# A change to a kernel

A Trainium2 kernel in raw Bass. Each change is traced through the code before it is run; then its result is given, and at the end why.

## The inputs

From the reference program:

~~~python
kernel_name = 'mk_xattn_ffn_d1_seqx_r8_4c5127'
~~~

The reference program's inputs, by name, type and shape:

~~~text
x: float32 [32, 64, 256]
ctx_2048: float32 [32, 64, 256]
L0_xattn_ln_w: float32 [256]
L0_xattn_ln_b: float32 [256]
L0_xattn_wq: float32 [2048, 256]
L0_xattn_wq_scale: float32 []
L0_xattn_q_in_scale: float32 [256]
L0_xattn_wqx: float32 [2048, 256]
L0_xattn_wqx_scale: float32 []
L0_xattn_qx_in_scale: float32 [256]
L0_xattn_wk: float32 [1024, 256]
L0_xattn_wk_scale: float32 []
L0_xattn_k_in_scale: float32 [256]
L0_xattn_wv: float32 [1024, 256]
L0_xattn_wv_scale: float32 []
L0_xattn_v_in_scale: float32 [256]
L0_xattn_w_kv_x: float32 [2048, 256]
L0_xattn_qln_w: float32 [128]
L0_xattn_qln_b: float32 [128]
L0_xattn_kln_w: float32 [128]
L0_xattn_kln_b: float32 [128]
L0_xattn_qxln_w: float32 [128]
L0_xattn_qxln_b: float32 [128]
L0_xattn_kxln_w: float32 [128]
L0_xattn_kxln_b: float32 [128]
L0_xattn_wproj: float32 [256, 4096]
L0_xattn_proj_w_scale: float32 []
L0_xattn_proj_in_scale: float32 []
L0_xattn_proj_smooth: float32 [4096]
L0_ffn_router_w: float32 [256, 8]
L0_ffn_w1: float32 [8, 256, 1024]
L0_ffn_w2: float32 [8, 512, 256]
L0_ffn_w_gate: float32 [256, 1024]
L0_ffn_w_up: float32 [256, 1024]
L0_ffn_w_down: float32 [1024, 256]
~~~

## The kernel

This version passes the check below. Parts that the changes do not touch are left out, as marked.

~~~python
from contextlib import ExitStack
import concourse.bass as bass
from concourse import mybir
F32 = mybir.dt.float32
F16 = mybir.dt.float16
BF16 = mybir.dt.bfloat16
U16 = mybir.dt.uint16
U32 = mybir.dt.uint32
I32 = mybir.dt.int32
ALU = mybir.AluOpType
ACT = mybir.ActivationFunctionType
AX = mybir.AxisListType
RADD = bass.bass_isa.ReduceOp.add
RMAX = bass.bass_isa.ReduceOp.max
P = 128
B, S, H = 32, 64, 256
T = B * S
NT = T // P
# ... lines 19 to 22 left out
BANK = 512
# ... lines 24 to 30 left out
SCALE = float(D) ** -0.5
# ... lines 32 to 35 left out
E, F, SF = 8, 512, 1024
FK = F // P
ET = (2 * T + E * (P - 1)) // P
TURN = 4
CODE = TURN + 2
# ... lines 41 to 46 stand in the diff
AC = CA / (WTOP * XS)
YU = 1 / (CA * WTOP)
# ... lines 49 to 53 left out
JQ, JQX, JK, JV = 0, 1, 2, 3
HLN_Q, HLN_QX, HLN_K, HLN_KX = 0, 1, 2, 3
# ... lines 56 to 62 stand in the diff
        def bank(name, stack=top):
            return stack.enter_context(nc.psum_tensor(name, [P, BANK], F32))
        def sem(name):
            return top.enter_context(nc.semaphore(name))
        x_sb = sb("x_sb", [P, NT, H], F32)
        col = sb("col", [P, NCOL], F32)
        ident = sb("ident", [P, P], F32)
# ... lines 70 to 78 stand in the diff
        ve3 = sb("ve3", [P, NT], F32)
        rs3 = sb("rs3", [P, NT], F32)
        EARLY = 12
        def moments(dve, tiles):
            for t in tiles:
                dve.bn_aggr(mv3[:, t, :], st3[:, t, :]).then_inc(s["mv3_done"], 1)
        def rstd3(pool, n, tiles):
            a, b = tiles.start, tiles.stop
            pool.wait_ge(s["mv3_done"], b)
            pool.tensor_scalar(ve3[:, a:b], mv3[:, a:b, 1], EPS, None, ALU.add).then_inc(s["ve3"], 1)
            pool.wait_ge(s["ve3"], n + 1)
            pool.tensor_tensor(rs3[:, a:b], ve3[:, a:b], neghalf[:, a:b], ALU.pow).then_inc(s["rs3"], 1)
        attn = top.enter_context(ExitStack())
        xq_all = sb("xq", [P, KT, 4, T], F16, attn)
        xq = [xq_all[:, :, j, :] for j in range(4)]
        w_hi = sb("w_hi", [P, KT, NG * BANK], F16, attn)
        w_lo = sb("w_lo", [P, KT, NG * BANK], F16, attn)
        ctxh = sb("ctxh", [P, KT, T], F16, attn)
        ctxl = sb("ctxl", [P, KT, T], F16, attn)
        wproj = sb("wproj", [P, KP, H], F16, attn)
        unit = sb("unit", [P, 5], F32, attn)
# ... lines 100 to 106 stand in the diff
                 "ctxh_done xh_done lnt_done raw_done proj_done norm_done tev_done sub_done sc_done pn_done "
                 "ptev_done pt_done cev_done pv_done catq_done x1_done po_done ssq_done sq_done exp_done rs_done "
                 "mx_done sum_done rc_done clip_done pool_var pool_ve pool_pw ve3 rs3 rw_in zero_set xbuf_zero "
                 "iota_done a_done ones_set before_set mv3_done n3_done xT_done t3_done router_done both_done "
# ... lines 111 to 120 stand in the diff
        def flat(ap):
            return ap.rearrange("p a b -> p (a b)")
        def row(ap, i):
            return flat(ap[:, bass.ds(i, 1), :])
        with ExitStack() as ph:
            cmat = sb("cmat", [P, P], F32, ph)
            ones = sb("ones", [P, P], F32, ph)
            cmat16 = sb("cmat16", [P, P], F16, ph)
            w16 = [sb(f"w16_{m}", [P, HC, H], F16, ph) for m in range(4)]
# ... lines 130 to 154 left out
            block = ph.enter_context(nc.Block())
# ... lines 156 to 165 left out
            def _(sp):
                sp.dma_start(col[:, :], cols).then_inc(s["cols_in"], 16)
                for c in range(4):
                    sp.dma_start(x_sb[:, 4 * c:4 * c + 4, :], x_t[:, 4 * c:4 * c + 4, :]).then_inc(s[f"x_in{c}"], 16)
                sp.wait_ge(s["w16_in1"], 16)
                sp.dma_start(cstage[:, :].rearrange("p (k t) -> p k t", k=KT), ctxT.rearrange("(k p) t -> p k t", p=P))\
                    .then_inc(s["ctx_in"], 16)
                for g in (2, 3):
                    for m in (0, 3):
                        n = wide_index(g, m)
                        sp.dma_start(w32[n][:, :, :], group_rows(g, m)).then_inc(s[f"w32_in{n}"], 16)
            @block.gpsimd
            def _(pool):
                pool.memset(cmat[:, :], -1.0 / D)
                pool.memset(ident[:, :], 0.0).then_inc(s["consts"], 1)
                pool.wait_ge(s["consts"], 1)
                pool.affine_select(out=ident[:, :], in_=ident[:, :], compare_op=ALU.not_equal, fill=1.0, base=0,
                                   pattern=[[-1, P]], channel_multiplier=1)
                pool.affine_select(out=cmat[:, :], in_=cmat[:, :], compare_op=ALU.not_equal, fill=1.0 - 1.0 / D, base=0,
                                   pattern=[[-1, P]], channel_multiplier=1).then_inc(s["consts"], 1)
                pool.memset(ones[:, :], 1.0)
                pool.memset(epsc[:, :], EPS)
                pool.memset(neghalf[:, :], -0.5).then_inc(s["consts"], 1)
                def load16(g, m):
                    pool.dma_start(w16[m][:, :, :], group_rows(g, m)).then_inc(s[f"w16_in{m}"], 16)
                for m in range(4):
                    load16(0, m)
                pool.wait_ge(s["consts"], 3)
                for c in range(NGRP):
                    at = slice(4 * c, 4 * c + 4)
                    pool.wait_ge(s["mv_done"], 4 * c + 4)
                    pool.tensor_scalar(var12[:, at], mv[:, at, 1], 1.0 + EPS, EPS * EPS, ALU.mult, ALU.add)\
                        .then_inc(s["ln_step"], 1)
                    pool.wait_ge(s["ln_step"], c + 1)
                    pool.tensor_tensor(rstd12[:, at], var12[:, at], neghalf[:, at], ALU.pow).then_inc(s["rstd_done"], 1)
                for g in range(1, NGRP):
                    for m in range(4):
                        if not wide(g, m):
                            pool.wait_ge(s["wc_done"], 4 * (g - 1) + m + 1)
                            load16(g, m)
                pool.dma_start(wproj[:, :, :], wprojT.rearrange("p (k n) -> p k n", n=H)).then_inc(s["wproj_in"], 16)
                pool.wait_ge(s["wproj_in"], 16)
            @block.vector
            def _(dve):
# ... lines 210 to 217 left out
                dve.tensor_reduce(ssum[:, :], inssq[:, :, :], axis=AX.X, op=ALU.add).then_inc(s["ssum_done"], 1)
# ... lines 219 to 248 left out
                def statistics(c):
                    dve.wait_ge(s[f"x_in{c}"], 16)
                    for t in range(4 * c, 4 * c + 4):
                        dve.bn_stats(st3[:, t, :], x_sb[:, t, :]).then_inc(s["st_done"], 1)
# ... lines 253 to 270 left out
                def quantize(g, k):
# ... lines 272 to 278 left out
                    dve.tensor_scalar(bits, bits, MAGIC, MAGIC, ALU.add, ALU.subtract).then_inc(s["xq_done"], 1)
# ... lines 280 to 327 left out
            def _(pe):
                def group(g, m):
                    if wide(g, m):
                        n = wide_index(g, m)
                        w, mat = w32[n], (ident if m == 3 else cmat)
                        pe.wait_ge(s[f"w32_in{n}"], 16)
                    else:
                        w, mat = w16[m], (ident16 if m == 3 else cmat16)
                        pe.wait_ge(s[f"w16_in{m}"], 16 * g + 16)
                    after(pe, "wlo_done", 4 * g + m - 1)
                    for k in range(KT):
                        for hd in range(HC):
                            last = pe.matmul(b_w[m % 2][k][:, hd * D:(hd + 1) * D], w[:, hd, k * P:(k + 1) * P], mat[:, :],
                                             start=True, stop=True)
                    last.then_inc(s["wc_done"], 1)
                def transposes(g):
                    pe.wait_ge(s["n2_done"], 4 * g + 4)
                    for k in range(KT):
                        after(pe, "lnt_done", 2 * (g - 1) + k + 1)
                        for t in range(4):
                            last = pe.transpose(tr[k][:, t * P:(t + 1) * P], n2[:, t, k * P:(k + 1) * P], ident[:, :])
                        last.then_inc(s["tr_done"], 1)
                pe.wait_ge(s["consts"], 3)
                pe.wait_ge(s["ssum_done"], 2)
                pe.matmul(b_sum[:, 0:4], ones[:, :], ssum[:, :], start=True, stop=True).then_inc(s["stot_done"], 1)
                pe.wait_ge(s["mats16"], 2)
                for g in range(NGRP):
                    group(g, 0)
                    group(g, 1)
                    transposes(g)
                    group(g, 2)
                    group(g, 3)
                    if g == 0:
                        pe.wait_ge(s["csum_done"], 1)
                        pe.matmul(b_sum[:, 4:6], ones[:, :], csum[:, :], start=True, stop=True).then_inc(s["ctot_done"], 1)
            @block.scalar
            def _(act):
# ... lines 365 to 373 left out
                def high(g, m):
                    gi = group_of(g, m)
                    act.wait_ge(s["wc_done"], 4 * g + m + 1)
                    for k in range(KT):
                        last = act.activation(w_hi[:, k, bass.ts(gi, BANK)], b_w[m % 2][k][:, :], ACT.Copy,
                                              scale=wscale[:, k, bass.ds(gi, 1)])
# ... lines 380 to 406 left out
        with ExitStack() as ph:
# ... lines 408 to 416 left out
            qT = sb("qT", [P, 2, GU * 2, HPG * S], F32, ph)
            v = sb("v", [P, 4, GU, D], F32, ph)
            prob = sb("prob", [P, 2, GU * 2, S], F32, ph)
            mx = sb("mx", [P, 2, GU * 2], F32, ph)
            sm = sb("sm", [P, 2, GU * 2], F32, ph)
            rc = sb("rc", [P, 2, GU * 2], F32, ph)
# ... lines 423 to 429 stand in the diff
            b_pt = bank("b_pt", ph)
# ... lines 431 to 433 left out
            block = ph.enter_context(nc.Block())
            def wide(ap, n):
                return ap.unsqueeze(2).to_broadcast([P, ap.shape[1], n])
            def run_slots(eng, steps, before_tail=None):
                def slot(i, r):
# ... lines 439 to 442 left out
                for N in range(-3, 4):
                    slot(N // 4, N % 4)
                with eng.Fori(1, NT - 1) as i:
                    for r in range(4):
                        slot(i, r)
                if before_tail is not None:
                    before_tail()
                for N in range(4 * (NT - 1), 4 * NT + 2):
# ... lines 451 to 457 stand in the diff
                    after(sp, "wsq_done", n)
                    sp.dma_start(nst[:, :], ffw[n, :, :]).then_inc(s["nst_in"], 16)
                sp.wait_ge(s["xbuf_zero"], 16 * ET)
            def pe_project(c):
                def step(pe, i, r):
                    n, kind, u = 4 * (4 * i + r) + c, r // 2, r % 2
                    after(pe, "raw_done", n - 1)
                    o = b_pj[c % 2][:, :]
                    at = (8 * kind + (u, 2 + 2 * u, 3 + 2 * u, 6 + u)[c]) * BANK
                    if kind == 1 and c in (0, 3):
# ... lines 468 to 491 left out
            def pe_scores(pe, i, r):
                N = 4 * i + r
# ... lines 494 to 500 left out
            def pe_probT(pe, i, r):
                N = 4 * i + r
# ... lines 503 to 507 left out
            def pe_values(pe, i, r):
                N = 4 * i + r
# ... lines 510 to 526 left out
            def act_raw(c):
                def step(act, i, r):
                    N = 4 * i + r
                    act.wait_ge(s["proj_done"], 4 * N + c + 1)
                    bk = b_pj[c % 2][:, :]
                    if c < NN:
# ... lines 533 to 536 left out
                        act.activation(raw[:, r % 2, c, :], bk, ACT.Copy).then_inc(s["raw_done"], 1)
                    else:
# ... lines 539 to 541 left out
                        act.activation(dst, bk, ACT.Copy, scale=unit[:, j:j + 1]).then_inc(s["raw_done"], 1)
                return step
            def act_tev(c):
                def step(act, i, r):
                    N, kind = 4 * i + r, r // 2
# ... lines 547 to 565 left out
            def act_ptev(act, i, r):
                N = 4 * i + r
                act.wait_ge(s["pt_done"], N + 1)
                after(act, "pv_done", N - 1)
                act.activation(flat(probT[:, r % 2, :, :]), b_pt[:, :], ACT.Copy).then_inc(s["ptev_done"], 1)
            def dve_squares(c):
                def step(dve, i, r):
# ... lines 573 to 575 left out
                    dve.tensor_reduce(ssq[:, r % 2, c, :], sq[:, (r * NN + c) % 2, :].rearrange("p (a b) -> p a b", b=D),
                                      axis=AX.X, op=ALU.add).then_inc(s["ssq_done"], 1)
                return step
            def dve_norm(c):
                def step(dve, i, r):
                    N = 4 * i + r
# ... lines 582 to 589 left out
            def dve_max(dve, i, r):
                N = 4 * i + r
                sc = b_sc[:, :].rearrange("p (a b) -> p a b", b=S)
                dve.wait_ge(s["sc_done"], N + 1)
                dve.tensor_reduce(mx[:, r % 2, :], sc, axis=AX.X, op=ALU.max).then_inc(s["mx_done"], 1)
            def dve_sub(dve, i, r):
                N = 4 * i + r
# ... lines 597 to 601 left out
            def dve_sum(dve, i, r):
                dve.wait_ge(s["exp_done"], 4 * i + r + 1)
                dve.tensor_reduce(sm[:, r % 2, :], prob[:, r % 2, :, :], axis=AX.X, op=ALU.add).then_inc(s["sum_done"], 1)
# ... lines 605 to 611 left out
            def dve_cat(dve, i, r):
                N = 4 * i + r
# ... lines 614 to 621 left out
            def dve_clip(dve, i, r):
                N = 4 * i + r
# ... lines 624 to 627 left out
            def dve_round(dve, i, r):
                dst = flat(catq[:, r % 2, :, :]).bitcast(U16)
                dve.wait_ge(s["clip_done"], 4 * i + r + 1)
                dve.tensor_scalar(dst, dst, MAGIC, MAGIC, ALU.add, ALU.subtract).then_inc(s["catq_done"], 1)
# ... lines 632 to 638 left out
            def dve_stats(dve, i, r):
                if r == 3:
                    dve.wait_ge(s["x1_done"], i + 1)
                    dve.bn_stats(row(st3, i), row(x_sb, i)).then_inc(s["st3_done"], 1)
            def pool_rstd(q):
                def step(pool, i, r):
                    N, kind = 4 * i + r, r // 2
# ... lines 646 to 654 left out
                    pool.tensor_tensor(vareps[:, r % 2, c, :], var[:, r % 2, c, :],
                                       epsc[:, 0:1].unsqueeze(2).to_broadcast(shape), ALU.add).then_inc(s["pool_ve"], 1)
                    pool.wait_ge(s["pool_ve"], e)
                    pool.tensor_tensor(root[:, r % 2, c, :], vareps[:, r % 2, c, :],
                                       neghalf[:, 0:1].unsqueeze(2).to_broadcast(shape), ALU.pow).then_inc(s["pool_pw"], 1)
# ... lines 660 to 666 left out
            def _(pe):
                run_slots(pe, [(1, pe_scores), (2, pe_transpose(0)), (3, pe_project(0)), (3, pe_project(1)), (2, pe_transpose(1)), (0, pe_probT), (-1, pe_values), (2, pe_transpose(2)), (3, pe_project(2)), (-2, pe_out), (3, pe_project(3))])
            @block.scalar
            def _(act):
                run_slots(act, [(2, act_tev(0)), (1, act_exp), (3, act_raw(0)), (3, act_raw(1)), (2, act_tev(1)), (0, act_ptev), (2, act_tev(2)), (0, act_weight_squares), (3, act_raw(2)), (3, act_raw(3))])
            @block.vector
            def _(dve):
                def early():
                    dve.wait_ge(s["st3_done"], EARLY)
                    moments(dve, range(EARLY))
                run_slots(dve, [(1, dve_max), (1, dve_sub), (2, dve_norm(1)), (2, dve_norm(2)), (3, dve_squares(0)), (3, dve_squares(1)), (1, dve_sum), (1, dve_recip), (1, dve_prob), (-1, dve_cat), (-1, dve_clip), (-1, dve_round), (3, dve_squares(2)), (3, dve_norm(0)), (-2, dve_residual), (-2, dve_stats)], early)
                dve.wait_ge(s["st3_done"], NT)
# ... lines 679 to 690 stand in the diff
        w1h = sb("w1h", [P, E, KT * 2 * F], F16, moe)
        w1l = sb("w1l", [P, E, KT * 2 * F], F16, moe)
# ... lines 693 to 699 stand in the diff
            NGT = T // BANK
            NF = SF // P
# ... lines 702 to 715 left out
            assert NT * E == P
            rw = sb("rw", [P, KT, E], F32, ph)
# ... lines 718 to 726 stand in the diff
            ntj = sb("ntj", [P, E], I32, ph)
            escan = [sb(f"escan{n}", [P, E], F32, ph) for n in range(4)]
            base = sb("base", [P, E], F32, ph)
            base2 = sb("base2", [P, E], F32, ph)
            posf = sb("posf", [P, 2, NT], F32, ph)
# ... lines 732 to 752 left out
            b_y = [bank(f"b_y{n}", ph) for n in range(4)]
            b_t3 = [b_g, b_u]
            b_lg, b_rank, b_tot, b_wt = b_y
            block = ph.enter_context(nc.Block())
            def run_slots3(eng, steps, between=None):
                def slot(g, f):
# ... lines 759 to 777 left out
            def expert_piece(g, f):
# ... lines 779 to 781 left out
                if m < 2:
                    at = slice(m * PIECE, (m + 1) * PIECE)
                    high, low = (w[:, bass.ds(e, 1), at].rearrange("p a b -> p (a b)") for w in (w1h, w1l))
                else:
                    high, low = row(w2h, e), row(w2l, e)
                return n, m, 16 * (2 * g + h) + 48, wsc[:, bass.ds(3 + 2 * e + m // 2, 1)], high, low
            @block.sync
            def _(sp):
                def load(n):
                    after(sp, "wl_done", n - 2)
                    sp.dma_start(stage[n % 3][:, :], ffw[n, :, :]).then_inc(s[f"wst_in{n % 3}"], 16)
# ... lines 793 to 824 stand in the diff
                dve.tensor_tensor(wjob[:, 3:NJ:2], wsum[:, 6:NPC:3], wsum[:, 7:NPC:3], ALU.add)
                dve.tensor_copy(wjob[:, 4:NJ:2], wsum[:, 8:NPC:3]).then_inc(s["wjob_done"], 1)
            def dve_scales_end(dve):
# ... lines 828 to 830 left out
                dve.tensor_scalar(wshift[:, :].bitcast(U32), whalf[:, :].bitcast(U32), 1, None, ALU.logical_shift_right)\
                    .then_inc(s["wsc_step"], 1)
                dve.wait_ge(s["wsc_step"], 2)
                dve.tensor_scalar(wroot[:, :].bitcast(U32), wshift[:, :].bitcast(U32), EXPONENT, None, ALU.bitwise_and)\
# ... lines 835 to 841 left out
            def dve_low(dve, piece):
                n, buf, came, scale, high, low = piece
# ... lines 844 to 846 left out
            def act_high(act, piece):
                n, buf, came, scale, high, low = piece
                act.wait_ge(s[f"wst_in{buf}"], came)
                act.activation(high, stage[buf][:, :], ACT.Copy, scale=scale).then_inc(s["wh_done"], 1)
            @block.tensor
            def _(pe):
# ... lines 853 to 860 left out
                pe.wait_ge(s["wjob_done"], 1)
# ... lines 862 to 876 left out
                def up(pe, g, f):
# ... lines 878 to 885 left out
                    last.then_inc(s["gu_done"], 1)
                def down(pe, g, f):
                    n = NF * g + f
                    pe.wait_ge(s["al_done"], n + 1)
                    if f == 0:
                        if isinstance(g, int) and g == 0:
                            pe.wait_ge(s["wl_done"], 6)
                            pe.wait_ge(s["counts_read"], 1)
# ... lines 894 to 901 left out
                def counts(f):
# ... lines 903 to 910 left out
            def _(act):
                for g in range(NGT):
                    act.wait_ge(s["n3_done"], 4 * g + 4)
                    act.activation(xn[:, 4 * g:4 * g + 4, 0:H], n3[g % 2], ACT.Copy, scale=XS).then_inc(s["xnh_done"], 1)
                    for k in range(KT):
                        act.wait_ge(s["t3_done"], 2 * g + k + 1)
                        act.activation(xh[:, k, g * BANK:(g + 1) * BANK], b_t3[g % 2][k][:, :], ACT.Copy, scale=XS)\
                            .then_inc(s["xh_done"], 1)
                        after(act, "router_done", g)
                        act.activation(xT[:, k, :], b_t3[g % 2][k][:, :], ACT.Copy).then_inc(s["xT_done"], 1)
                    if g == 0:
                        act.wait_ge(s["wsc_done"], 1)
                        act_high(act, shared_piece(0))
                        act_high(act, shared_piece(1))
                        act_high(act, shared_piece(2))
                    if g == 1:
                        act_high(act, shared_piece(3))
                    if g == 2:
                        act_high(act, shared_piece(4))
                        act_high(act, shared_piece(5))
                act.wait_ge(s["gap_done"], 1)
                act.activation(egap[:, :], gap[:, :], ACT.Exp).then_inc(s["egap_done"], 1)
                act.wait_ge(s["us_done"], 4)
                def gate(act, g, f):
                    n = NF * g + f
                    act.wait_ge(s["gu_done"], n + 1)
                    after(act, "a_done", n - 1)
                    act.activation(sg[f % 2][:, :], b_g[f % 2][:, :], ACT.Silu, scale=us[:, 0:1]).then_inc(s["sg_done"], 1)
                def weights(act, g, f):
                    if f % 4 < 3:
                        act_high(act, expert_piece(g, f))
                def high(act, g, f):
                    n = NF * g + f
                    act.wait_ge(s["a_done"], n + 1)
                    after(act, "ys_done", n - AB + 1)
                    act.activation(ah[f % AB][:, :], a32[f % 2][:, :], ACT.Copy).then_inc(s["ah_done"], 1)
                run_slots3(act, [(0, gate), (0, weights), (0, high)])
            @block.vector
            def _(dve):
                steps = [0]
                def link(ins):
                    steps[0] += 1
                    ins.then_inc(s["route_step"], 1)
                    dve.wait_ge(s["route_step"], steps[0])
# ... lines 955 to 968 left out
                for g in range(NGT):
                    dve.wait_ge(s["xnh_done"], g + 1)
                    dve.scalar_tensor_tensor(xn[:, 4 * g:4 * g + 4, H:2 * H], n3[g % 2], XS,
                                             xn[:, 4 * g:4 * g + 4, 0:H], ALU.mult, ALU.subtract).then_inc(s["xn_done"], 1)
# ... lines 973 to 1006 left out
                dve.tensor_tensor(both, hot[0], hot[1], ALU.add).then_inc(s["both_done"], 1)
# ... lines 1008 to 1013 left out
                def scores():
# ... lines 1015 to 1018 left out
                def counts():
                    dve.wait_ge(s["rank_done"], 1)
                    dve.tensor_copy(scan[0], b_tot[:, 0:NT * E].rearrange("p (a b) -> p a b", b=E))
                    dve.tensor_copy(rank, b_rank[:, 0:NT * E].rearrange("p (a b) -> p a b", b=E))\
                        .then_inc(s["counts_read"], 1)
                    dve.wait_ge(s["counts_read"], 1)
                def scans():
# ... lines 1026 to 1036 left out
                    link(dve.tensor_tensor(base[:, :], escan[3][:, :], escan[0][:, :], ALU.subtract))
                    link(dve.tensor_scalar(base2[:, :], base[:, :], float(P), None, ALU.mult))
                def rows():
                    link(dve.tensor_tensor(where, scan[4], scan[0], ALU.subtract))
                    link(dve.tensor_tensor(where2, where, rank, ALU.add))
                    link(dve.tensor_tensor(where3, where2, base2[:, :].unsqueeze(1).to_broadcast([P, NT, E]), ALU.add))
                    for j in range(2):
                        last = dve.tensor_tensor(picked[j], hot[j], where3, ALU.mult)
                    link(last)
# ... lines 1046 to 1056 stand in the diff
                    link(dve.tensor_tensor(past[:, :, :], iota_f[:, :].unsqueeze(2).to_broadcast([P, ET, E]),
                                           escan[3][:, :].unsqueeze(1).to_broadcast([P, ET, E]), ALU.is_ge))
                    link(dve.tensor_reduce(eidx[:, :], past[:, :, :], axis=AX.X, op=ALU.add))
                    dve.memset(eidx7[:, ET:ET + CODE], 0.0)
                    link(dve.tensor_scalar(eidx7[:, 0:ET], eidx[:, :], float(E - 1), None, ALU.min))
                    def digit(n):
                        return eidx7[:, n:n + ET:TURN]
                    link(dve.tensor_copy(codef[CODE - 1][:, :], digit(CODE - 1)))
                    for n in range(CODE - 2, -1, -1):
                        link(dve.scalar_tensor_tensor(codef[n][:, :], codef[n + 1][:, :], float(E), digit(n),
                                                      ALU.mult, ALU.add))
                    dve.tensor_copy(ecode[:, :], codef[0][:, :])
                    link(dve.tensor_tensor(ehot[:, :, :], iota_f[:, 0:E].unsqueeze(1).to_broadcast([P, ET, E]),
# ... lines 1070 to 1076 stand in the diff
                    dve.scalar_tensor_tensor(al[f % AB][:, :], a32[f % 2][:, :], 1.0, ah[f % AB][:, :],
                                             ALU.mult, ALU.subtract).then_inc(s["al_done"], 1)
                def product(dve, g, f):
                    n = NF * g + f
                    dve.wait_ge(s["sg_done"], n + 1)
                    after(dve, "al_done", n - 1)
# ... lines 1083 to 1087 left out
                def outputs(dve, g, f):
                    if f == NF - 1:
                        dve.wait_ge(s["ys_done"], NF * g + NF)
                        for t in range(4):
                            xi = row(x_sb, 4 * g + t)
                            dve.scalar_tensor_tensor(xi, b_y[t][:, 0:H], us[:, 2:3], xi, ALU.mult, ALU.add)\
# ... lines 1094 to 1096 left out
        normed.close()
        with ExitStack() as ph:
# ... lines 1099 to 1112 stand in the diff
            up1i = sb("up1i", [P, ET], F32, ph)
            up2 = sb("up2", [P, ET], F32, ph)
            ug = sb("ug", [P, ET], F32, ph)
# ... lines 1116 to 1121 stand in the diff
            b_x = ph.enter_context(nc.psum_tensor("b_x", [P, 2, 2 * H], F16))
            b_g = [bank(f"b_eg{n}", ph) for n in range(2)]
            b_u = [bank(f"b_eu{n}", ph) for n in range(2)]
            b_y = bank("b_ey", ph)
            block = ph.enter_context(nc.Block())
            x_rows = xbuf.rearrange("(t p) d -> p t d", p=P)
            def slots(eng, slot):
                for t in range(TURN):
                    slot(t, t % 2)
                with eng.Fori(1, NQT) as q:
                    for n in range(TURN):
                        slot(TURN * q + n, n % 2)
                for t in range(NQT * TURN, ET):
                    slot(t, t % 2)
            def exists(t):
                return not isinstance(t, int) or t < ET
# ... lines 1138 to 1144 stand in the diff
                        .then_inc(s["xg_in"], 16)
                sp.wait_ge(s["xg_in"], 16 * NQT)
# ... lines 1147 to 1157 stand in the diff
                def gather_T(t, n, m):
                    if m == 0:
                        pe.wait_ge(s["xg_in"], 16 * (t // TURN + 1) if isinstance(t, int) else 16 // TURN * t + 16)
                    after(pe, "gl_done", t)
                    for k in range(2 * KT):
                        last = pe.transpose(b_x[:, 0, k * P:(k + 1) * P], row(xg, t)[:, k * P:(k + 1) * P], ident16[:, :])
# ... lines 1164 to 1175 left out
                def product_T(t, n):
# ... lines 1177 to 1181 left out
                    last.then_inc(s["aT_done"], 1)
                def second(t, n, e):
                    pe.wait_ge(s["aTl_done"], t + 1)
# ... lines 1185 to 1221 left out
            def _(act):
                def high(t, n):
                    act.wait_ge(s["gT_done"], t + 1)
                    after(act, "eh_done", t - 1)
                    act.activation(gh[n][:, :], b_x[:, 0, 0:H], ACT.Copy).then_inc(s["gh_done"], 1)
                def gate(t, n):
                    act.wait_ge(s["eh_done"], t + 1)
                    act.activation(sg[n][:, :], b_g[n][:, :], ACT.Silu, scale=ug[:, bass.ds(t, 1)])\
                        .then_inc(s["esg_done"], 1)
                def split(t, n):
                    act.wait_ge(s["ea_done"], t + 1)
                    after(act, "aT_done", t - 1)
                    act.activation(ah[n][:, :], a32[n][:, :], ACT.Copy).then_inc(s["eah_done"], 1)
                def high_T(t, n):
                    act.wait_ge(s["aT_done"], t + 1)
                    after(act, "ey_done", t - 1)
# ... lines 1238 to 1244 stand in the diff
                high(1, 1)
                gate(0, 0)
                split(0, 0)
                high(2, 0)
                gate(1, 1)
                split(1, 1)
                high_T(0, 0)
                def slot(t, n):
                    if exists(t + 2):
                        gate(t + 2, n)
                    if exists(t + 3):
                        high(t + 3, 1 - n)
                    if exists(t + 2):
                        split(t + 2, n)
                    output(t, n)
                    if exists(t + 1):
                        high_T(t + 1, 1 - n)
                slots(act, slot)
            @block.vector
            def _(dve):
                for n, o in ((3, up1), (4, up2)):
                    tm = (tmp, tmp2)[n - 3]
                    pw = upow[:, n:3 + 2 * E:2].unsqueeze(1).to_broadcast([P, ET, E])
                    dve.tensor_tensor(tm[:, :, :], ehot[:, :, :], pw, ALU.mult).then_inc(s["unit_step"], 1)
                dve.wait_ge(s["unit_step"], 2)
                dve.tensor_reduce(up1[:, :], tmp[:, :, :], axis=AX.X, op=ALU.add).then_inc(s["unit_step"], 1)
                dve.tensor_reduce(up2[:, :], tmp2[:, :, :], axis=AX.X, op=ALU.add).then_inc(s["unit_step"], 1)
                dve.wait_ge(s["unit_step"], 4)
                dve.tensor_scalar(ug[:, :], up1[:, :], 1 / (WTOP * XS), None, ALU.mult)
                dve.reciprocal(up1i[:, :], up1[:, :])
                dve.tensor_tensor(uy0[:, :], up1[:, :], up1[:, :], ALU.mult).then_inc(s["unit_step"], 1)
                dve.wait_ge(s["unit_step"], 5)
                dve.tensor_scalar(uu[:, :], up1i[:, :], AC, None, ALU.mult)
                dve.scalar_tensor_tensor(uy[:, :], uy0[:, :], YU, up2[:, :], ALU.mult, ALU.mult)\
                    .then_inc(s["units_done"], 1)
                dve.wait_ge(s["units_done"], 1)
# ... lines 1281 to 1286 stand in the diff
                    dve.scalar_tensor_tensor(a32[n][:, :], b_u[n][:, :], uu[:, bass.ds(t, 1)], sg[n][:, :],
                                             ALU.mult, ALU.mult).then_inc(s["ea_done"], 1)
                def split(t, n):
                    dve.wait_ge(s["eah_done"], t + 1)
                    dve.scalar_tensor_tensor(al[n][:, :], a32[n][:, :], 1.0, ah[n][:, :], ALU.mult, ALU.subtract)\
                        .then_inc(s["eal_done"], 1)
                def low_T(t, n):
                    dve.wait_ge(s["aTh_done"], t + 1)
                    dve.tensor_copy(aTl[n][:, :], b_a[:, 1, :]).then_inc(s["aTl_done"], 1)
# ... lines 1296 to 1303 left out
                def slot(t, n):
# ... lines 1305 to 1309 left out
                        split(t + 2, n)
# ... lines 1311 to 1344 stand in the diff
    from concourse.bass_utils import run_bass_kernel_spmd as run
    def tr(a):
        return np.ascontiguousarray(np.asarray(a).T)
    def columns(name):
        return np.asarray(inputs[name]).reshape(-1, P).T
    def scalar(name):
        return np.broadcast_to(np.asarray(inputs[name]).reshape(1, 1), (P, 1))
# ... lines 1352 to 1362 left out
    arrays = {
# ... lines 1364 to 1366 left out
        "w_all": np.ascontiguousarray(w_all.reshape(-1, HC, D, H).transpose(0, 2, 1, 3)).reshape(-1, D, HC * H),
        "wprojT": np.ascontiguousarray(tr(inputs[a + "wproj"]).reshape(KP, P, H).transpose(1, 0, 2)).reshape(P, KP * H),
    }
    w1, w2, w_gate, w_up, w_down = (np.asarray(inputs["L0_ffn_" + n]) for n in ("w1", "w2", "w_gate", "w_up", "w_down"))
    def pieces(w):
        return w.reshape(-1, PIECE // w.shape[1], P, w.shape[1]).transpose(0, 2, 1, 3).reshape(-1, P, PIECE)
    experts = [part for e in range(E) for part in (pieces(w1[e]), pieces(w2[e]))]
    arrays["router_w"] = np.ascontiguousarray(inputs["L0_ffn_router_w"])
    arrays["ffw"] = np.ascontiguousarray(np.concatenate([pieces(w_gate), pieces(w_up), pieces(w_down)] + experts))
# ... lines 1376 to 1382 stand in the diff
~~~

## The check

Each version is built for the chip and then run in the instruction-level simulator with its race detector on. The run must end, and the outputs must be finite and agree with the reference within bounds. A version can fail by a data race, a semaphore race, a deadlock, NaN or inf, wrong values, a read of memory that it has not written, or a refusal by the build. The simulator fills memory that was never written with NaN and refuses most reads of bytes that still belong to an earlier tile. The race detector takes semaphore waits and drains, with what follows from them, as order. Queue order serves between TensorE's matmuls and transposes, except in the row-tile case below; on another engine it does not order a compute instruction's write after an earlier compute instruction's read, whatever the distance. It also counts as data races, when nothing orders them, two engines on one PSUM bank and 32-partition quadrant, reads included; two matmuls from different row tiles of one tiling mode into one bank and quadrant; and two Pool instructions in which different Q7 cores both read or both write the same 16 partitions, the cores being counted from each operand's start partition. A wait on an engine's compute instruction covers its earlier compute instructions. Most reads of SBUF or PSUM bytes last written under another tensor's name are refused, padding included.

## Change 1, to the kernel above

~~~diff
--- before.py
+++ after.py
@@ -41,6 +41,7 @@
 NJ = 3 + 2 * E
 PIECE = 1024
 NPC = 6 + 3 * E
+ROW = 2 * H + 4
 XS = 2.0 ** 8
 WTOP = 2.0 ** 12
 CA = 2.0 ** 5
@@ -56,7 +57,7 @@
 def build(nc, x, ctxT, cols, w_all, wprojT,
           router, ffw, out):
     x_t = x.rearrange("p (n d) -> p n d", d=H)
-    out_t = out.rearrange("p (n d) -> p n d", d=H)
+    out_t = out[0:T, :].rearrange("(n p) d -> p n d", p=P)
     with ExitStack() as top:
         def sb(name, shape, dt, stack=top):
             return stack.enter_context(nc.sbuf_tensor(name, shape, dt))
@@ -70,9 +71,7 @@
         epsc = sb("epsc", [P, 1], F32)
         neghalf = sb("neghalf", [P, NT], F32)
         ident16 = sb("ident16", [P, P], F16)
-        xbuf = nc.dram_tensor("xbuf", [ET * P, 2 * H], F16, kind="Internal").ap()
-        ybuf = nc.dram_tensor("ybuf", [2 * T + ET * P, H], F32, kind="Internal").ap()
-        home = nc.dram_tensor("home", [P * ET, 1], I32, kind="Internal").ap()
+        xbuf = nc.dram_tensor("xbuf", [ET * P, ROW], F16, kind="Internal").ap()
         wsum = sb("wsum", [P, NPC], F32)
         st3 = sb("st3", [P, NT, 6], F32)
         mv3 = sb("mv3", [P, NT, 2], F32)
@@ -100,7 +99,7 @@
         unit2 = sb("unit2", [P, 5], F32, attn)
         rsm = sb("rsm", [P, KP], F32, attn)
         cout = sb("cout", [P, 1], F32, attn)
-        names = ("spare_done spare_set goes_in xg_in aT_done aTh_done aTl_done wst_in1 wst_in0 cscaled w16_in0 "
+        names = ("spare_done share_set xg_in aT_done aTh_done aTl_done wst_in1 wst_in0 cscaled w16_in0 "
                  "w16_in1 w16_in2 w16_in3 w32_in0 w32_in1 w32_in2 w32_in3 mats16 wproj_in cols_in wc_done consts ctx_in "
                  "y_done q16_done xq_done wlo_done whi_done "
                  "small_done st_done t_done ssum_done stot_done sstep sinv_done wsq4_done csum_done ctot_done wscale_done n2_done tr_done ctx_step "
@@ -111,10 +110,9 @@
                  "rank_done xl_done gap_done egap_done route_step st3_done xn_done xnh_done scattered wl_done "
                  "wsc_step wsc_done wh_done al_done x2_done us_done sg_done ah_done ys_done "
                  "gu_done ysb_done gT_done y_out gl_done ea_done eh_done eal_done ey_done gh_done esg_done "
-                 "eah_done units_done unit_step sum_a sum_b out_done counts_read ctx_2048 pos_done wjob_done "
+                 "eah_done units_done unit_step x_out counts_read ctx_2048 pos_done wjob_done "
                  "wsq_done wtot_done nst_in wst_in2 x ln_step mv_done rstd_done x_in0 x_in1 x_in2 x_in3").split()
         s = {n: sem(n) for n in names}
-        back_in = [sem(f"back_in{c}") for c in range(NT // 2)]
         def after(eng, name, count):
             if not (isinstance(count, int) and count <= 0):
                 eng.wait_ge(s[name], count)
@@ -423,7 +421,7 @@
             probT = sb("probT", [P, 2, GU, P], F32, ph)
             cat16 = sb("cat16", [P, GU * HPG, P], BF16, ph)
             catq = sb("catq", [P, 2, GU * HPG, P], F16, ph)
-            zero = sb("zero", [P, 2 * H], F16, ph)
+            zero = sb("zero", [P, ROW], F16, ph)
             nst = sb("nst", [P, PIECE], F32, ph)
             b_pj = [bank(f"b_pj{n}", ph) for n in range(2)]
             b_tr = bank("b_tr", ph)
@@ -451,7 +449,7 @@
                     slot(N // 4, N % 4)
             @block.sync
             def _(sp):
-                sp.wait_ge(s["zero_set"], 1)
+                sp.wait_ge(s["zero_set"], 2)
                 with sp.Fori(0, ET) as t:
                     sp.dma_start(xbuf[bass.ts(t, P), :], zero[:, :]).then_inc(s["xbuf_zero"], 16)
                 for n in range(NPC):
@@ -679,12 +677,14 @@
             @block.gpsimd
             def _(pool):
                 pool.memset(zero[:, :], 0.0).then_inc(s["zero_set"], 1)
+                pool.wait_ge(s["zero_set"], 1)
+                pool.iota(zero[:, 2 * H:2 * H + 2].bitcast(I32), pattern=[[0, 1]], base=T, channel_multiplier=1)\
+                    .then_inc(s["zero_set"], 1)
                 run_slots(pool, [(3, pool_rstd(0)), (3, pool_rstd(1))])
                 rstd3(pool, 0, range(EARLY))
         attn.close()
         moe = top.enter_context(ExitStack())
         pos = sb("pos", [P, 2, NT], U32, moe)
-        score = sb("score", [P, 2, NT], F32, moe)
         ecode = sb("ecode", [P, -(-ET // TURN)], I32, moe)
         ehot = sb("ehot", [P, ET, E], F32, moe)
         upow = sb("upow", [P, 3 + 2 * E], F32, moe)
@@ -693,7 +693,7 @@
         w2h = sb("w2h", [P, E, FK * H], F16, moe)
         w2l = sb("w2l", [P, E, FK * H], F16, moe)
         normed = moe.enter_context(ExitStack())
-        xn = sb("xn", [P, NT, 2 * H], F16, normed)
+        xn = sb("xn", [P, NT, ROW], F16, normed)
         xh = sb("xh", [P, KT, T], F16, normed)
         xl = sb("xl", [P, KT, T], F16, normed)
         with ExitStack() as ph:
@@ -718,9 +718,9 @@
             top8 = sb("top8", [P, NT, 8], F32, ph)
             idx8 = sb("idx8", [P, NT, 8], U32, ph)
             idxf = sb("idxf", [P, NT, 2], F32, ph)
-            plow, ptile, hpos = (sb(n, [P, 2, NT], U32, ph) for n in ("plow", "ptile", "hpos"))
-            own = sb("own", [P, 2, NT], I32, ph)
-            spare = sb("spare", [P, ET], I32, ph)
+            score = sb("score", [P, 2, NT], F32, ph)
+            own = xn[:, :, 2 * H:2 * H + 2].bitcast(I32)
+            share = xn[:, :, 2 * H + 2:ROW].bitcast(F32)
             iota_i = sb("iota_i", [P, ET], I32, ph)
             iota_f = sb("iota_f", [P, ET], F32, ph)
             nti = sb("nti", [P, E], I32, ph)
@@ -793,32 +793,29 @@
                 for n in range(3):
                     load(n)
                 sp.dma_start(rw[:, :, :], router.rearrange("(k p) e -> p k e", p=P)).then_inc(s["rw_in"], 16)
-                sp.wait_ge(s["spare_done"], 1)
-                sp.dma_start(home.rearrange("(p t) o -> p (t o)", p=P), spare[:, :]).then_inc(s["spare_set"], 16)
                 for n in range(3, NPC):
                     load(n)
             @block.gpsimd
             def _(pool):
                 pool.memset(ones, 1.0).then_inc(s["ones_set"], 1)
                 rstd3(pool, 1, range(EARLY, NT))
-                pool.iota(spare[:, :], pattern=[[P, ET]], base=2 * T, channel_multiplier=1).then_inc(s["spare_done"], 1)
-                pool.iota(own[:, :, :], pattern=[[1, 2], [2 * P, NT]], base=0, channel_multiplier=2)
+                pool.iota(own, pattern=[[P, NT], [0, 1]], base=0, channel_multiplier=1)
                 pool.iota(iota_i[:, :], pattern=[[1, ET]], base=0, channel_multiplier=0).then_inc(s["iota_done"], 1)
                 pool.wait_ge(s["ones_set"], 1)
                 pool.affine_select(out=before, in_=ones, compare_op=ALU.is_gt, fill=0.0, base=0,
                                    pattern=[[1, P]], channel_multiplier=-1).then_inc(s["before_set"], 1)
                 pool.wait_ge(s["before_set"], 1)
                 pool.wait_ge(s["pos_done"], 1)
-                pool.wait_ge(s["spare_set"], 16)
-                for t in range(NT):
-                    for slot in range(2):
+                for slot in range(2):
+                    after(pool, "scattered", 16 * NT * slot)
+                    pool.tensor_copy(share, score[:, slot, :].unsqueeze(2)).then_inc(s["share_set"], 1)
+                    pool.wait_ge(s["share_set"], slot + 1)
+                    for t in range(NT):
+                        pool.wait_ge(s["gu_done"], (NT * slot + t) // 2 + 3)
                         pool.indirect_dma_start(xbuf[:, :],
                                                 bass.IndirectOffsetOnAxis(ap=pos[:, slot, t:t + 1], axis=0),
                                                 xn[:, t, :], None).then_inc(s["scattered"], 16)
-                        pool.indirect_dma_start(home[:, :],
-                                                bass.IndirectOffsetOnAxis(ap=hpos[:, slot, t:t + 1], axis=0),
-                                                own[:, slot, t:t + 1], None).then_inc(s["scattered"], 16)
-                pool.wait_ge(s["scattered"], 16 * 4 * NT)
+                pool.wait_ge(s["scattered"], 16 * 2 * NT)
             def dve_scales(dve):
                 dve.wait_ge(s["wsq_done"], NPC)
                 dve.tensor_tensor(wjob[:, 0:3], wsum[:, 0:6:2], wsum[:, 1:6:2], ALU.add)
@@ -1046,11 +1043,7 @@
                     for j in range(2):
                         last = dve.tensor_reduce(posf[:, j, :], picked[j], axis=AX.X, op=ALU.add)
                     link(last)
-                    link(dve.tensor_copy(pos[:, :, :], posf[:, :, :]))
-                    dve.tensor_scalar(plow[:, :, :], pos[:, :, :], P - 1, None, ALU.bitwise_and)
-                    link(dve.tensor_scalar(ptile[:, :, :], pos[:, :, :], 7, None, ALU.logical_shift_right))
-                    dve.scalar_tensor_tensor(hpos[:, :, :], plow[:, :, :], float(ET), ptile[:, :, :], ALU.mult, ALU.add)\
-                        .then_inc(s["pos_done"], 1)
+                    dve.tensor_copy(pos[:, :, :], posf[:, :, :]).then_inc(s["pos_done"], 1)
                     dve.wait_ge(s["pos_done"], 1)
                 def tiles():
                     past = ehot
@@ -1070,7 +1063,7 @@
                                            eidx7[:, 0:ET].unsqueeze(2).to_broadcast([P, ET, E]), ALU.is_equal))
                 def routing(f):
                     if f < 5:
-                        (counts, scans, rows, scores, tiles)[f]()
+                        (counts, scores, scans, rows, tiles)[f]()
                 def low(dve, g, f):
                     n = NF * g + f
                     dve.wait_ge(s["ah_done"], n + 1)
@@ -1099,14 +1092,13 @@
             NQT = ET // TURN
             REST = ET - NQT * TURN
             assert REST >= 3 and TURN % 2 == 0
-            xg = sb("xg", [P, ET, 2 * H], F16, ph)
+            xg = sb("xg", [P, ET, ROW], F16, ph)
             gh = [sb(f"gh{n}", [P, KT * P], F16, ph) for n in range(2)]
             gl = [sb(f"gl{n}", [P, KT * P], F16, ph) for n in range(2)]
             sg = [sb(f"esg{n}", [P, BANK], F32, ph) for n in range(2)]
             a32 = [sb(f"ea{n}", [P, BANK], F32, ph) for n in range(2)]
             ah = [sb(f"eah{n}", [P, BANK], F16, ph) for n in range(2)]
             al = [sb(f"eal{n}", [P, BANK], F16, ph) for n in range(2)]
-            goes = sb("goes", [P, ET], I32, ph)
             tmp = sb("tmp", [P, ET, E], F32, ph)
             tmp2 = sb("tmp2", [P, ET, E], F32, ph)
             up1 = sb("up1", [P, ET], F32, ph)
@@ -1116,6 +1108,7 @@
             uu = sb("uu", [P, ET], F32, ph)
             uy0 = sb("uy0", [P, ET], F32, ph)
             uy = sb("uy", [P, ET], F32, ph)
+            uys = sb("uys", [P, ET], F32, ph)
             aTh = [sb(f"aTh{n}", [P, FK * P], F16, ph) for n in range(2)]
             aTl = [sb(f"aTl{n}", [P, FK * P], F16, ph) for n in range(2)]
             b_a = ph.enter_context(nc.psum_tensor("b_a", [P, 2, FK * P], F16))
@@ -1138,7 +1131,7 @@
             @block.sync
             def _(sp):
                 sp.dma_start(xg[:, 0:TURN, :], x_rows[:, 0:TURN, :]).then_inc(s["xg_in"], 16)
-                sp.dma_start(goes[:, :], home.rearrange("(p t) o -> p (t o)", p=P)).then_inc(s["goes_in"], 16)
+                sp.dma_start(out_t, x_sb[:, :, :]).then_inc(s["x_out"], 16)
                 with sp.Fori(1, NQT) as q:
                     sp.wait_ge(s["xg_in"], 16 * q)
                     sp.dma_start(xg[:, bass.ds(TURN * q, TURN), :], x_rows[:, bass.ds(TURN * q, TURN), :])\
@@ -1147,11 +1140,12 @@
                 sp.dma_start(xg[:, NQT * TURN:ET, :], x_rows[:, NQT * TURN:ET, :]).then_inc(s["xg_in"], 16)
             @block.gpsimd
             def _(pool):
-                pool.wait_ge(s["goes_in"], 16)
+                pool.wait_ge(s["x_out"], 16)
                 for t in range(ET):
                     pool.wait_ge(s["ysb_done"], t + 1)
-                    pool.indirect_dma_start(ybuf[:, :], bass.IndirectOffsetOnAxis(ap=goes[:, t:t + 1], axis=0),
-                                            xg[:, t, :].bitcast(F32), None).then_inc(s["y_out"], 16)
+                    after(pool, "y_out", 16 * t)
+                    pool.indirect_dma_start(out[:, :], bass.IndirectOffsetOnAxis(ap=xg[:, t, 2 * H:2 * H + 2].bitcast(I32), axis=0),
+                                            xg[:, t, 0:2 * H].bitcast(F32), None, compute_op=ALU.add).then_inc(s["y_out"], 16)
                 pool.wait_ge(s["y_out"], 16 * ET)
             @block.tensor
             def _(pe):
@@ -1238,7 +1232,7 @@
                     act.activation(aTh[n][:, :], b_a[:, 0, :], ACT.Copy).then_inc(s["aTh_done"], 1)
                 def output(t, n):
                     act.wait_ge(s["ey_done"], t + 1)
-                    act.activation(row(xg, t).bitcast(F32), b_y[:, 0:H], ACT.Copy, scale=uy[:, bass.ds(t, 1)])\
+                    act.activation(row(xg, t)[:, 0:2 * H].bitcast(F32), b_y[:, 0:H], ACT.Copy, scale=uys[:, bass.ds(t, 1)])\
                         .then_inc(s["ysb_done"], 1)
                 act.wait_ge(s["units_done"], 1)
                 high(0, 0)
@@ -1281,6 +1275,8 @@
                 def low(t, n):
                     dve.wait_ge(s["gh_done"], t + 1)
                     dve.tensor_copy(gl[n][:, :], b_x[:, 0, H:2 * H]).then_inc(s["gl_done"], 1)
+                    dve.tensor_tensor(uys[:, bass.ds(t, 1)], uy[:, bass.ds(t, 1)],
+                                      row(xg, t)[:, 2 * H + 2:ROW].bitcast(F32), ALU.mult)
                 def product(t, n):
                     dve.wait_ge(s["esg_done"], t + 1)
                     after(dve, "eal_done", t - 1)
@@ -1311,34 +1307,6 @@
                     if exists(t + 1):
                         low_T(t + 1, 1 - n)
                 slots(dve, slot)
-        with ExitStack() as ph:
-            CT = 2
-            back = sb("back", [P, NT, 2, H], F32, ph)
-            y_t = ybuf[0:2 * T, :].rearrange("(n p s) d -> p n s d", p=P, s=2)
-            block = ph.enter_context(nc.Block())
-            @block.sync
-            def _(sp):
-                for c in range(NT // CT):
-                    sp.dma_start(back[:, c * CT:(c + 1) * CT, :, :], y_t[:, c * CT:(c + 1) * CT, :, :])\
-                        .then_inc(back_in[c], 16)
-            @block.vector
-            def _(dve):
-                for c in range(NT // CT):
-                    dve.wait_ge(back_in[c], 16)
-                    for t in range(c * CT, (c + 1) * CT):
-                        dve.scalar_tensor_tensor(back[:, t, 0, :], back[:, t, 0, :], score[:, 0, t:t + 1], x_sb[:, t, :],
-                                                 ALU.mult, ALU.add).then_inc(s["sum_a"], 1)
-                    for t in range(c * CT, (c + 1) * CT):
-                        dve.wait_ge(s["sum_a"], t + 1)
-                        dve.scalar_tensor_tensor(x_sb[:, t, :], back[:, t, 1, :], score[:, 1, t:t + 1], back[:, t, 0, :],
-                                                 ALU.mult, ALU.add).then_inc(s["sum_b"], 1)
-            @block.scalar
-            def _(act):
-                for c in range(NT // CT):
-                    act.wait_ge(s["sum_b"], CT * (c + 1))
-                    act.dma_start(out_t[:, c * CT:(c + 1) * CT, :], x_sb[:, c * CT:(c + 1) * CT, :])\
-                        .then_inc(s["out_done"], 16)
-                act.wait_ge(s["out_done"], 16 * (NT // CT))
 def kernel(**inputs):
     import numpy as np
     import concourse.bacc as bacc
@@ -1376,7 +1344,7 @@
     nc = bacc.Bacc("TRN2", target_bir_lowering=False, num_devices=1)
     args = [nc.dram_tensor(f"in_{n}", v.shape, mybir.dt.from_np(v.dtype), kind="ExternalInput").ap()
             for n, v in arrays.items()]
-    out = nc.dram_tensor("out_0", (P, NT * H), F32, kind="ExternalOutput").ap()
+    out = nc.dram_tensor("out_0", (T + P, H), F32, kind="ExternalOutput").ap()
     build(nc, *args, out)
     r = run(nc, [{f"in_{n}": v for n, v in arrays.items()}], core_ids=[0])
-    return np.ascontiguousarray(r.results[0]["out_0"].reshape(P, NT, H).transpose(1, 0, 2)).reshape(B, S, H)
+    return np.ascontiguousarray(r.results[0]["out_0"][:T]).reshape(B, S, H)
~~~

### Trace

1. The hunks, in order.
- `ROW = 2 * H + 4` = 516 F16, 1032 bytes a row.
- `out_t` becomes a row view of `out[0:T, :]`.
- `xbuf` widens to ROW; `ybuf` and `home` go.
- Semaphores `share_set` and `x_out` come; `spare_set`, `goes_in`, `sum_a`, `sum_b`, `out_done`, `back_in` go.
- `zero` widens to ROW; SP waits `zero_set` 2; Pool adds an iota into `zero[:, 512:514]`.
- `score` moves from `moe` to the routing phase; `xn` widens; `own` and `share` become views of `xn` columns 512:514 and 514:516.
- SP drops the `home` fill; Pool writes `own` and `share` and scatters per slot.
- `pos_done` moves to the copy into `pos`; `scores` moves before `scans` and `rows`.
- `xg` widens, `goes` goes, `uys` comes.
- SP stores `x_sb` into `out_t`; Pool scatter-adds into `out`.
- `output` scales by `uys`; `low` writes `uys`.
- The combine phase goes; `out` is (T + P, H).

2. Constants. T = 2048, NT = 16, ET = (4096 + 1016) // 128 = 39, NQT = 9, REST = 3, NF = 8, NGT = 4. Growth is 8 bytes per row: 128 bytes for `xn`, 312 for `xg`, 156 for `uys`, while `goes` frees 156.

3. Alignment. Column 512 sits at byte 1024 and column 514 at byte 1028 of a row of 1032 bytes. All three are multiples of 4, so the I32 and F32 views start at their element size, given a tensor base on a 4-byte boundary.

4. Zero fill. The memset increments `zero_set` to 1, `pool.wait_ge(s["zero_set"], 1)` orders the iota after it, and the iota brings it to 2, which SP waits for. Padding rows carry index 2048 + p and share 0.0. The iota starts at partition 0, so each Q7 core stays on its own 16 partitions.

5. Scatter into `xbuf`. The iota on `own` has no increment, but the next iota increments `iota_done`. Is the DMA read of `own` ordered? `pool.wait_ge(s["before_set"], 1)` waits on a later Pool instruction, which covers the earlier ones. Is `score` ready? `scores` is now f = 1 and `rows` f = 3, both on VectorE, so `pos_done` covers it. Slot 0: `after` with count 0 does nothing, the copy brings `share_set` to 1, and Pool waits for 1. Slot 1: `after(pool, "scattered", 256)` is all 16 DMAs of slot 0, the only ones issued, so the overwrite of `share` follows their reads. The end wait is 512 = 32 DMAs. The body of `scores` is left out, so its independence from `scans` and `rows` is not shown.

6. The pacing wait. `(NT * slot + t) // 2 + 3` gives 3 at the first trip, 11 at slot 1, t = 0, and 31 // 2 + 3 = 18 at the last. `up` increments `gu_done` once per (g, f), and `gate` waits for n + 1 up to 32, so 18 is reached. No printed TensorE line waits on `scattered`. Several increments meet this wait, all from one engine in order, which is an ordinary counter.

7. Who writes the new bytes of `xn` before the scatter? Columns 0:256 come from ScalarE, 256:512 from VectorE after `xnh_done`, printed before the routing steps and covered by `pos_done`; 512:516 come from Pool as in step 5. All 516 columns are written under the name `xn`.

8. Store of `x_sb`. `sp.dma_start(out_t, x_sb[:, :, :])` has no wait; the last writer, `outputs`, is in the previous block. The order rests on the block boundary, the same boundary that orders the `xbuf` gathers after the scatter. The Trainium skill does not say what a block boundary does, and the printed code has no other wait. Pool's `wait_ge(s["x_out"], 16)` puts every accumulate after the store.

9. Accumulating scatter. The Trainium skill, "DMA: Bandwidth & Descriptors", states that accumulation needs the GpSimd queue, that indices must be unique within one DMA, and that accumulates on the same bytes need a wait between them. The queue is Pool. A tile belongs to one expert, and a token picks two different experts, so real indices are unique. Padding row p has index 2048 + p, and real rows lie below 2048. `after(pool, "y_out", 16 * t)` waits 0, 16, ..., 608 at t = 38, with one DMA in flight at a time. That closes the ordering.

10. Rows 2048 to 2175 of `out`. `out_t` covers only `out[0:T, :]`, so the store never writes them. The capacity is 39 × 128 = 4992 rows for 4096 real ones, so 896 padding rows exist on any routing. Each has index 2048 + p, and `compute_op=ALU.add` reads the destination before it writes. The same page states that the accumulate reads its destination. No printed line writes these 128 rows first. The read of unwritten memory is certain; it comes at the first tile with padding, the end of the first expert's rows. The simulator fills such bytes with NaN, so the rows hold NaN plus 0. The host returns `[:T]`, so that NaN does not reach the compared array. Rows 2048 and up of `out_0` itself remain NaN at the end.

11. Write of `uys`. In `low(t)` the new `tensor_tensor` reads `uy`, ordered by `dve.wait_ge(s["units_done"], 1)`, and `xg` column 514:516. That read follows `gh_done` t + 1, then `gT_done` t + 1, then the TensorE wait on `xg_in`; the wait is made at m == 0 for a group of TURN, and the call sites are left out. Both inputs start at partition 0. Nothing writes columns 512:516 of `xg` after the load, since `output` writes only 0:512.

12. Read of `uys`. The multiply comes after the increment of `gl_done` and carries none. Is ScalarE's `scale=uys[:, t]` ordered? `output(t)` waits `ey_done` t + 1, `second` waits `aTl_done` t + 1, and `low_T(t)` increments that on VectorE. `low_T(t)` depends on `product(t)`, whose banks need `gl` from `low(t)`, so it stands after `low(t)` in VectorE's program. A wait on it covers the multiply, and the suspicion closes.

13. Arithmetic. The old result was x + score0·y0 + score1·y1. The new one adds y scaled by uy·score to x twice, which differs only by rounding. Row n·128 + p of `out` matches `own` = 128n + p and the host reshape. `gather_T` slices columns up to 512 of the wider row, unchanged.

14. Removed block. Its waits on `back_in`, `sum_a`, `sum_b` and `out_done` go with their increments. The final wait `y_out` 624 covers all output writes. SP's removed `spare_done` wait guarded only `home`.

15. Weighing. The semaphore chains close in steps 4, 5, 9 and 12. The one finding is step 10: accumulates read rows 2048 to 2175 of `out`, which nothing wrote, on every schedule. The stated rule for never-written memory is a NaN fill, not a refusal, and these rows are cut off before comparison, while the refusals concern bytes of another tensor, which does not apply here. The forecast is therefore a pass, with step 10 as the open risk of E or G. The riskiest ordered new access is ScalarE's read of `uys`, closed by `pe.wait_ge(s["aTl_done"], t + 1)`.

Verdict before the run: it passes the check (chance of passing: 57 in 100).

### Result

The version produced NaN or inf.

~~~text
NonfiniteError: xn has 2 nan elements, 0.0030281007751937986%
~~~

## Trying a fix

The message counts 2 NaN elements in a read of `xn`, 0.003028 percent: 2 of 66048, which is 128 × 516, one `xn[:, t, :]` with ROW columns as F16. Only the scatter into `xbuf` reads such a slice. Columns 514:516 hold the two halves of the F32 `share`; a low half is arbitrary mantissa bits, and with its five exponent bits set it reads as an F16 NaN. `own` cannot: its halves stay below 2048 and at 0. The widened F16 row set this off. The rows must travel as raw integers: an F16 `xbuf` would only move the fault to the `xg` loads, so `xbuf` becomes U16 and every DMA on it takes a U16 view. Step 10's unwritten rows of `out` get zeros too.

~~~diff
--- before.py
+++ after.py
@@ -72,5 +72,5 @@
         neghalf = sb("neghalf", [P, NT], F32)
         ident16 = sb("ident16", [P, P], F16)
-        xbuf = nc.dram_tensor("xbuf", [ET * P, ROW], F16, kind="Internal").ap()
+        xbuf = nc.dram_tensor("xbuf", [ET * P, ROW], U16, kind="Internal").ap()
         wsum = sb("wsum", [P, NPC], F32)
         st3 = sb("st3", [P, NT, 6], F32)
@@ -451,10 +451,12 @@
             def _(sp):
                 sp.wait_ge(s["zero_set"], 2)
+                sp.dma_start(out[T:T + P, :], zero[:, 0:2 * H].bitcast(F32)).then_inc(s["x_out"], 16)
                 with sp.Fori(0, ET) as t:
-                    sp.dma_start(xbuf[bass.ts(t, P), :], zero[:, :]).then_inc(s["xbuf_zero"], 16)
+                    sp.dma_start(xbuf[bass.ts(t, P), :], zero[:, :].bitcast(U16)).then_inc(s["xbuf_zero"], 16)
                 for n in range(NPC):
                     after(sp, "wsq_done", n)
                     sp.dma_start(nst[:, :], ffw[n, :, :]).then_inc(s["nst_in"], 16)
                 sp.wait_ge(s["xbuf_zero"], 16 * ET)
+                sp.wait_ge(s["x_out"], 16)
             def pe_project(c):
                 def step(pe, i, r):
@@ -815,5 +817,5 @@
                         pool.indirect_dma_start(xbuf[:, :],
                                                 bass.IndirectOffsetOnAxis(ap=pos[:, slot, t:t + 1], axis=0),
-                                                xn[:, t, :], None).then_inc(s["scattered"], 16)
+                                                xn[:, t, :].bitcast(U16), None).then_inc(s["scattered"], 16)
                 pool.wait_ge(s["scattered"], 16 * 2 * NT)
             def dve_scales(dve):
@@ -1131,15 +1133,15 @@
             @block.sync
             def _(sp):
-                sp.dma_start(xg[:, 0:TURN, :], x_rows[:, 0:TURN, :]).then_inc(s["xg_in"], 16)
+                sp.dma_start(xg[:, 0:TURN, :].bitcast(U16), x_rows[:, 0:TURN, :]).then_inc(s["xg_in"], 16)
                 sp.dma_start(out_t, x_sb[:, :, :]).then_inc(s["x_out"], 16)
                 with sp.Fori(1, NQT) as q:
                     sp.wait_ge(s["xg_in"], 16 * q)
-                    sp.dma_start(xg[:, bass.ds(TURN * q, TURN), :], x_rows[:, bass.ds(TURN * q, TURN), :])\
+                    sp.dma_start(xg[:, bass.ds(TURN * q, TURN), :].bitcast(U16), x_rows[:, bass.ds(TURN * q, TURN), :])\
                         .then_inc(s["xg_in"], 16)
                 sp.wait_ge(s["xg_in"], 16 * NQT)
-                sp.dma_start(xg[:, NQT * TURN:ET, :], x_rows[:, NQT * TURN:ET, :]).then_inc(s["xg_in"], 16)
+                sp.dma_start(xg[:, NQT * TURN:ET, :].bitcast(U16), x_rows[:, NQT * TURN:ET, :]).then_inc(s["xg_in"], 16)
             @block.gpsimd
             def _(pool):
-                pool.wait_ge(s["x_out"], 16)
+                pool.wait_ge(s["x_out"], 32)
                 for t in range(ET):
                     pool.wait_ge(s["ysb_done"], t + 1)
~~~

An integer view has no NaN patterns, and source and destination share U16, so nothing is cast. The zero store fills rows 2048 to 2175 before any accumulate. SP waits for `x_out` 16 before it issues the later store, and Pool waits for 32, so the shared count stays ordered. No space is added. The remaining risks are U16 views with a register offset and accesses behind the first stop, which have not yet run. Chance of passing: 77 in 100.

The patched version passed the check.

The run confirms that U16 views end the stop and that the added zero store is accepted. The same row bytes move, so for those rows it likely only quiets the check (not run on a chip). The host returns `[:T]`, so the values in rows 2048 to 2175 of `out` do not reach the compared array with or without the store. "Must travel as raw integers" is too strong: a separate tensor for `share` would likely also do (not run). Five set exponent bits alone can mean infinity; NaN also needs a nonzero fraction.

## Why change 1 failed

The message reports NaN elements in `xn`. That they are counted in the dtype of the read, F16, whatever dtype wrote the bytes, follows from the count of 66048 elements and from the patch that passed. Before the change `xn` held only F16 values and `score` stood in its own F32 tensor, so no half of an fp32 number was read as F16. Source and destination of the scatter were both F16, so no cast occurs and likely only the checker objects.

The trace in hindsight. Step 7 closed with "All 516 columns are written under the name `xn`." It checked the writer and the name, and assumed the bytes were finite in the dtype of the read. Step 3 checked the same views for alignment only. The printed code showed the mismatch: `share` is an F32 view of an F16 tensor, while the scatter source `xn[:, t, :]` has no bitcast. If the low bits are evenly spread, about one low half in 32 is NaN, over 4096 scores; the lines that compute `score` are left out, so that spread is not shown.

Step 10's counts hold, but its risk was not what stopped the run. The patched version writes those rows of `out`; no message shows that they held NaN or that the store was needed. Its place for the first padding, "the end of the first expert's rows", fails where that expert's count is a multiple of 128. Step 15's "The one finding is step 10" was false. Its "a NaN fill, not a refusal" was also wrong as a reading of the check, which lists a read of memory that the version has not written among the failures.

To carry over. When a change packs F32 or I32 values into a 16-bit float tensor through `bitcast`, check every DMA or instruction that reads the packed columns in the 16-bit dtype: half of a 32-bit value can be a NaN pattern there.
